# A change to a kernel

A Trainium2 kernel in raw Bass for eight cores. Each change is traced through the code before it is run; then its result is given, and at the end why.

## The inputs

From the reference program:

~~~python
kernel_name = 'mk_seq_preln_d1_jaxref_1024_152cb6'
def setup_inputs(seed: int = 0):
    np.random.seed(seed)
    _w = jnp.asarray
    def _L0_attn_setup():
        import jax, jax.numpy as jnp
        import numpy as np
        HEADS = 16
        DIM_HEAD = 64
        EPS = 1e-08
        key = jax.random.key(seed)
        ks = jax.random.split(key, 5)
        B, N, D = (2, 2048, 1024)
        inner = HEADS * DIM_HEAD
        return {'x': jax.random.normal(ks[0], (B, N, D), jnp.float32), 'Wq': jax.random.normal(ks[1], (D, inner), jnp.float32) * D ** (-0.5), 'Wkv': jax.random.normal(ks[2], (D, 2 * inner), jnp.float32) * D ** (-0.5), 'Wo': jax.random.normal(ks[3], (inner, D), jnp.float32) * inner ** (-0.5), 'bo': jax.random.normal(ks[4], (D,), jnp.float32) * 0.02}
    _L0_attn_in = _L0_attn_setup()
    def _L0_ffn_setup():
        import jax, jax.numpy as jnp
        import numpy as np
        B, S, D, H, E = (4, 2048, 1024, 2048, 8)
        key = jax.random.key(seed)
        ks = jax.random.split(key, 8)
        scale = 0.02
        return {'x': jax.random.normal(ks[0], (B, S, D), dtype=jnp.float32), 'Wr': jax.random.normal(ks[1], (D, E), dtype=jnp.float32) * scale, 'br': jnp.zeros((E,), dtype=jnp.float32), 'W1': jax.random.normal(ks[2], (E, D, H), dtype=jnp.float32) * scale, 'b1': jnp.zeros((E, H), dtype=jnp.float32), 'W2': jax.random.normal(ks[3], (E, H, D), dtype=jnp.float32) * scale, 'b2': jnp.zeros((E, D), dtype=jnp.float32)}
    _L0_ffn_in = _L0_ffn_setup()
    _d = {
        "L0_attn_x": _L0_attn_in["x"],
        "L0_attn_Wq": _L0_attn_in["Wq"],
        "L0_attn_Wkv": _L0_attn_in["Wkv"],
        "L0_attn_Wo": _L0_attn_in["Wo"],
        "L0_attn_bo": _L0_attn_in["bo"],
        "L0_ffn_Wr": _L0_ffn_in["Wr"],
        "L0_ffn_br": _L0_ffn_in["br"],
        "L0_ffn_W1": _L0_ffn_in["W1"],
        "L0_ffn_b1": _L0_ffn_in["b1"],
        "L0_ffn_W2": _L0_ffn_in["W2"],
        "L0_ffn_b2": _L0_ffn_in["b2"],
    }
    _x0 = _d["L0_attn_x"]
    _d["L0_attn_x"] = jax.random.normal(jax.random.fold_in(jax.random.key(seed), 1), (8, 4096, 1024), dtype=_x0.dtype)
    del _x0
    return _d
~~~

## The kernel

This version passes the check below. Parts that the changes do not touch are left out, as marked.

~~~python
import numpy as np
import ml_dtypes
import concourse.bass as bass
import concourse.mybir as mybir
from concourse.bass_utils import run_bass_kernel_spmd
from concourse.bass_core_rust import IndirectOffsetOnAxis
from contextlib import ExitStack
F32 = mybir.dt.float32
BF16 = mybir.dt.bfloat16
I32 = mybir.dt.int32
AF = mybir.ActivationFunctionType
ALU = mybir.AluOpType
AX = mybir.AxisListType
N, DM, NHEAD, DH, NE, HFF = 4096, 1024, 16, 64, 8, 2048
NT, NG = 32, 8
EPS_LN = 1e-5
# ... lines 17 to 25 stand in the diff
W1C, W2C = 4 * HFF + 16, 8 * DM + DM
PIECES = 4
XC = DM + DM // 2
SKIP = 16384.0
class Steps:
    def __init__(self, eng, sem):
        self.eng, self.sem, self.n = eng, sem, 0
    def done(self, inst):
        inst.then_inc(self.sem, 1)
        self.n += 1
    def wait(self):
        self.eng.wait_ge(self.sem, self.n)
class Room:
    def __init__(self, nc, base):
        self.nc, self.base, self.here = nc, base, 0
    def at(self, offset):
        self.here = offset
    def put(self, name, shape, dtype):
        size = 4 if dtype in (F32, I32) else 2
        for n in shape[1:]:
            size *= n
        t = self.nc.alloc_sbuf_tensor_at(name, shape, dtype, offset=self.base + self.here)
        self.here += (size + 31) // 32 * 32
        assert self.here <= 2 * ROOM, name
        return t
def table_columns():
    at, out = 0, {}
    for name, n in (("first", NE), ("place", NE), ("k128", NT), ("iota_b", 128), ("iota_a", NTL), ("start", NTL),
                    ("inner", NTL), ("part", 1), ("piece", NRUN * PIECES), ("tile1", NT)):
        out[name] = (at, at + n)
        at += n
    return out, at
TAB, TABC = table_columns()
ROOM = 101888
def build_program(debug=False):
# ... lines 61 to 66 left out
    x_in = din("x_in", [N, DM])
    wq = din("wq", [DM, DM])
    wkv = din("wkv", [DM, 2 * DM])
    wo = din("wo", [DM, DM])
    bo_b = din("bo_b", [128, DM])
    wr = din("wr", [DM, NE])
    br_b = din("br_b", [128, NE])
    w1 = din("w1", [NE, DM, HFF])
    b1_l = din("b1_l", [NE, 128, 16])
    w2 = din("w2", [NE, HFF, DM])
    b2_b = din("b2_b", [NE, 128, DM])
    tri_in = din("tri", [128, 2, 128], BF16)
    before_in = din("before", [128, 128], BF16)
    all1_in = din("all1", [128, 128], BF16)
    tab_in = din("tab", [128, TABC])
    ident_in = din("ident", [128, 128], BF16)
    y_out = nc.dram_tensor("y_out", [N, DM], F32, kind="ExternalOutput").ap()
    kv_hbm = dscr("kv_hbm", [8, 128, NG, KVC], BF16)
# ... lines 85 to 88 left out
    sem = lambda name: ctx.enter_context(nc.semaphore(name))
    sb = lambda *a: ctx.enter_context(nc.sbuf_tensor(*a))
    ident = sb("ident_s", [128, 128], BF16)
    tri = sb("tri_s", [128, 2, 128], BF16)
    before = sb("before_s", [128, 128], BF16)
    all1 = sb("all1_s", [128, 128], BF16)
    tab_sb = sb("tab_sb", [128, TABC], F32)
    tab = lambda name: tab_sb[:, TAB[name][0]:TAB[name][1]]
    bo_sb = sb("bo_sb", [128, DM], F32)
    br_sb = sb("br_sb", [128, NE], F32)
# ... lines 99 to 107 left out
    where = Room(nc, nc.sbuf_base - 2 * ROOM)
    where.at(0)
    wo_bf = where.put("wo_bf", [128, 8, DM], BF16)
    attn_tm = where.put("attn_tm", [128, RING, 4, 128], BF16)
    attn_fm = where.put("attn_fm", [128, 2, 8, 128], BF16)
    x2_sb = where.put("x2_sb", [128, 4, DM], F32)
    xn2_tm = where.put("xn2_tm", [128, 4, DM], BF16)
# ... lines 115 to 117 left out
    bn1_sb = where.put("bn1_sb", [128, 2, 12], F32)
    mv1_sb = where.put("mv1_sb", [128, 2, 2], F32)
    var1_sb = where.put("var1_sb", [128, 2], F32)
    rstd1_sb = where.put("rstd1_sb", [128, 2], F32)
    mr1_sb = where.put("mr1_sb", [128, 2], F32)
    bn2_sb = where.put("bn2_sb", [128, 4, 12], F32)
    mv2_sb = where.put("mv2_sb", [128, 4, 2], F32)
    var2_sb = where.put("var2_sb", [128, 4], F32)
    rstd2_sb = where.put("rstd2_sb", [128, 4], F32)
    mr2_sb = where.put("mr2_sb", [128, 4], F32)
    tail_end = where.here
    wkv_bf = where.put("wkv_bf", [128, 8, 2 * DM], BF16)
# ... lines 130 to 140 stand in the diff
    w1_odd = where.put("w1_odd", [128, W1C], F32)
    w2_odd = where.put("w2_odd", [128, W2C], F32)
    where.at(max(where.here, tail_end))
    w1_even = where.put("w1_even", [128, W1C], F32)
    w2_even = where.put("w2_even", [128, W2C], F32)
    xT_sb = where.put("xT_sb", [128, 2, 8, 128], BF16)
    h_buf = where.put("h_buf", [128, 2, 16, 128], BF16)
    routing_at = where.here
# ... lines 149 to 183 left out
    routing_end = where.here
    for i in range(3):
        rows[i] = where.put("row%d" % i, [128, XC], F32)
    where.at(routing_at)
    for i in range(3, NROW):
        rows[i] = where.put("row%d" % i, [128, XC], F32)
    y_tmp = where.put("y_tmp", [128, 2, DM], F32)
    assert where.here <= routing_end
    w1_run, w2_run = (w1_even, w1_odd), (w2_even, w2_odd)
    PS01 = ctx.enter_context(nc.psum_tensor("PS01", [128, 2, 2, 512], F32))
    PO = ctx.enter_context(nc.psum_tensor("PO", [128, 2, 4, 128], F32))
    PA = ctx.enter_context(nc.psum_tensor("PA", [128, 512], F32))
    PB = ctx.enter_context(nc.psum_tensor("PB", [128, 512], F32))
    BANK = (PA[:], PB[:])
    TURN = (PA[:].bitcast(BF16), PB[:].bitcast(BF16))
# ... lines 199 to 212 stand in the diff
    s_var1, s_rstd1, s_xn, s_ones = sem("s_var1"), sem("s_rstd1"), sem("s_xn"), sem("s_ones")
    s_f, s_fc = sem("s_f"), sem("s_fc")
    s_s, s_exp, s_msk, s_o, s_nrm = (sem("s_" + n) for n in ("s", "exp", "msk", "o", "nrm"))
    s_xbo = sem("s_xbo")
    s_var2, s_rstd2, s_xn2 = sem("s_var2"), sem("s_rstd2"), sem("s_xn2")
    s_sub, s_pe, s_hot, s_rk = (sem("s_" + n) for n in ("sub", "pe", "hot", "rk"))
    s_wix, s_idp, s_id, s_ids, s_gp, s_g, s_gs = (sem("s_" + n) for n in ("wix", "idp", "id", "ids", "gp", "g", "gs"))
    s_xp, s_xc, s_h1, s_h, s_y, s_ya, s_yb = (sem("s_" + n) for n in ("xp", "xc", "h1", "h", "y", "ya", "yb"))
    NS = NG * 8
# ... lines 222 to 239 stand in the diff
        for i in range(4):
            out += [("turn", t + i + 1, 0)] if i < 3 else []
            out += [("out", t + i, 0), ("out", t + i, 1)]
        route = [("turn2", t, 0)]
        for i in range(4):
            route += [("turn2", t + i + 1, 0)] if i < 3 else []
            route += [("route", t + i, 0)]
        return out, route
    fills, fill_no = [], {}
    def number(item):
        fill_no[item] = len(fills)
        fills.append(item)
# ... lines 252 to 276 stand in the diff
                    room_left += per_unit + edge.get(here, 0)
                n = here
# ... lines 279 to 293 stand in the diff
                put(act_at, n + 2, "rstd2", a // 4)
                put(sp_at, n + 2, "x2", a // 4)
# ... lines 296 to 313 stand in the diff
            n += 1 if r == 0 else PIECES
            n += RUN - 1 if r < t // RUN else t % RUN
        return 16 * n
# ... lines 317 to 334 stand in the diff
        store_xn2(e, NG - 1)
        for i in range(NROW):
            e.wait_ge(s_out[i], 16 * (NTL // NROW))
    def transfer(e, what, a):
        if what == "x":
            load_x(e, a)
        elif what == "xb":
            load_xb(e, a)
        elif what == "x2":
            store_x2(e, a)
# ... lines 345 to 385 stand in the diff
                    ).then_inc(s_x2st, 16)
    def store_xn2(e, qc):
        e.wait_ge(s_xn2, 4 * (qc + 1))
        e.dma_start(row_hbm[qc * 512:(qc + 1) * 512, DM:XC].bitcast(BF16).rearrange("(t p) d -> p t d", p=128),
                    xn2_tm[:]).then_inc(s_xn2st, 16)
    def wait_stage_b(e):
        e.wait_ge(s_fc, len(fills))
        e.wait_ge(s_x2st, 16 * NG)
# ... lines 394 to 406 stand in the diff
            n = CONVERT_FROM + i * (CONVERT_TO - CONVERT_FROM) // (NE * 24)
            if n >= unit0[8 * qc + 8] - 8:
                add_bias(e, qc)
                qc += 1
            e.wait_ge(s_s, 2 * n)
            convert(e, i // 24, i % 24)
        for qc in range(qc, NG):
            add_bias(e, qc)
        for table, at, bias in ((w1_hbm, 4 * HFF, b1_l), (w2_hbm, 8 * DM, b2_b)):
            e.dma_start(table.rearrange("(e p) c -> p e c", p=128)[:, :, at:], bias.rearrange("e p c -> p e c")
# ... lines 417 to 419 left out
        e.wait_ge(s_x2st, 16 * NG)
        e.wait_ge(s_xn2st, 16 * NG)
# ... lines 422 to 430 left out
        for t in range(NTL):
# ... lines 432 to 444 left out
                wh, wb, ws = (w1_hbm, w1_run, s_w1) if j < 2 else (w2_hbm, w2_run, s_w2)
                for k in (j % 2 * 2, j % 2 * 2 + 1):
                    fetch_piece(e, wh, wb, r, k, ws)
            if t % RUN < RUN - 1:
                e.wait_ge(s_ya, 2 * (t + 1))
                fetch_changed(e, w2_hbm, w2_run, t + 1, s_w2, last_row)
            e.wait_ge(s_yb, 2 * (t + 1))
# ... lines 452 to 457 stand in the diff
            to, rows_in = w1_hbm[sl, i * HFF // 2:(i + 1) * HFF // 2], w1[ex, i * 128:(i + 1) * 128, :]
        else:
            i -= 8
            to, rows_in = w2_hbm[sl, i * DM // 2:(i + 1) * DM // 2], w2[ex, i * 128:(i + 1) * 128, :]
# ... lines 462 to 468 stand in the diff
        e.indirect_dma_start(rows[t % NROW][:], None, row_hbm, IndirectOffsetOnAxis(gidx[:, t:t + 1], 0)
                             ).then_inc(s_row[t % NROW], 16)
    def fetch_changed(e, src, dst, t, landing, last_row):
        par = t // RUN % 2
        e.indirect_dma_start(dst[par][:], None, src, IndirectOffsetOnAxis(widx[:, t:t + 1], 0),
                             bounds_check=last_row, oob_is_err=False).then_inc(landing[par], 16)
    def fetch_piece(e, src, dst, r, k, landing):
        c = src.shape[1] // PIECES
        e.indirect_dma_start(dst[r % 2][:, k * c:(k + 1) * c], None, src.rearrange("r (k c) -> (r k) c", k=PIECES),
                             IndirectOffsetOnAxis(pidx[:, r, k:k + 1], 0)).then_inc(landing[r % 2], 16)
    def tensor_prog(e):
        def fill(k, i):
            what, a, j = fills[k]
            if i == 0:
                if what == "xturn":
                    e.wait_ge(s_xn, a + 1)
                elif what == "v":
                    e.wait_ge(s_fc, fill_no["xturn", a, 0] + 1)
                elif what in ("k", "q"):
                    e.wait_ge(s_fc, fill_no["xturn", 4 * a + 3, 0] + 1)
                elif what == "turn":
                    e.wait_ge(s_nrm, 8 * (a // 4) + 8)
                elif what == "out":
                    e.wait_ge(s_fc, fill_no["turn", a, 0] + 1)
                elif what == "turn2":
# ... lines 494 to 511 stand in the diff
                m = e.matmul(bank, attn_fm[:, a % 2, i, :], wo_bf[:, i, j * 512:(j + 1) * 512],
                             start=i == 0, stop=i == 7)
            elif what == "turn2":
                m = e.transpose(turned, xn2_tm[:, a % 4, at], ident[:])
            elif what == "route":
# ... lines 517 to 558 stand in the diff
            if n < NU:
# ... lines 560 to 566 stand in the diff
            if n >= LAG:
                weighted(n - LAG)
        for part in TAIL:
            for k in part:
                for i in range(8):
                    fill(k, i)
        e.wait_ge(s_hot, 1)
        hot = hot_bf[:].rearrange("p e t -> p (e t)")
        e.matmul(RK[:, 0:NE * NT], before[:], hot, start=True, stop=True)
        e.matmul(RK[:, NE * NT:2 * NE * NT], all1[:], hot, start=True, stop=True).then_inc(s_rk, 1)
# ... lines 577 to 586 left out
        def turn_rows(t):
# ... lines 588 to 590 left out
            xn = rows[t % NROW][:, DM:XC].bitcast(BF16)
            for dc in range(8):
                i = e.transpose(TURN[0][:, dc * 128:(dc + 1) * 128],
                                xn[:, dc * 128:(dc + 1) * 128], ident[:])
            i.then_inc(s_xp, 1)
        turn_rows(0)
        for t in range(NTL):
            par = t // RUN % 2
            w1_t = w1_run[par][:, 0:4 * HFF].bitcast(BF16).rearrange("p (c h) -> p c h", h=HFF)
            w2_t = w2_run[par][:, 0:8 * DM].bitcast(BF16).rearrange("p (c d) -> p c d", d=DM)
            e.wait_ge(s_xc, t + 1)
            e.wait_ge(s_w1[par], landed(t))
            for hc in range(16):
                if t and hc % 4 == 0:
                    e.wait_ge(s_h, 16 * (t - 1) + hc + 4)
                for dc in range(8):
                    i = e.matmul(H1[hc // 4][:, hc % 4 * 128:(hc % 4 + 1) * 128], w1_t[:, dc, hc * 128:(hc + 1) * 128],
                                 xT_sb[:, t % 2, dc, :], start=dc == 0, stop=dc == 7)
# ... lines 609 to 612 left out
            e.wait_ge(s_w2[par], landed(t))
            if t == 0:
                e.wait_ge(s_gs, 1)
            for half in range(2):
                if t:
                    e.wait_ge(s_ya, 2 * (t - 1) + half + 1)
                for hc in range(16):
                    if half == 0 and hc % 4 == 0:
                        e.wait_ge(s_h, 16 * t + hc + 4)
                    i = e.matmul(PV[half], h_buf[:, t % 2, hc, :], w2_t[:, hc, half * 512:(half + 1) * 512],
                                 start=hc == 0, stop=hc == 15)
# ... lines 624 to 635 stand in the diff
            own.wait()
            e.tensor_scalar_add(var1_sb[:], mv1_sb[:, :, 1], EPS_LN).then_inc(s_var1, 1)
        def norm1(p):
# ... lines 639 to 677 stand in the diff
                e.tensor_copy(xn2_fm[:, a % 2], turned).then_inc(s_fc, 1)
            elif what == "out":
                sl = slice(j * 512, (j + 1) * 512)
                e.wait_ge(s_xbo, a + 1)
                e.tensor_add(x2_sb[:, a % 4, sl], bank, x2_sb[:, a % 4, sl]).then_inc(s_fc, 1)
                e.wait_ge(s_fc, k + 1)
                own.done(e.bn_stats(bn2_sb[:, a % 4, j * 6:j * 6 + 6], x2_sb[:, a % 4, sl]))
                if j:
# ... lines 686 to 691 stand in the diff
            e.tensor_scalar_add(var2_sb[:], mv2_sb[:, :, 1], EPS_LN).then_inc(s_var2, 1)
        def norm2(t):
            qc, qt = t // 4, t % 4
            if qt == 0:
                e.wait_ge(s_rstd2, qc + 1)
                own.done(e.scalar_tensor_tensor(mr2_sb[:], mv2_sb[:, :, 0], -1.0, rstd2_sb[:], ALU.mult, ALU.mult))
                own.wait()
                if qc:
                    e.wait_ge(s_xn2st, 16 * qc)
            e.tensor_scalar(xn2_tm[:, qt, :], x2_sb[:, qt, :], rstd2_sb[:, qt:qt + 1], mr2_sb[:, qt:qt + 1],
                            ALU.mult, ALU.add).then_inc(s_xn2, 1)
        def masks(n):
            u, kb, d = units[n]
            e.wait_ge(s_exp, n + 1)
            p = pT_sb[:, n % NPT, :, d * 128:(d + 1) * 128]
            e.tensor_mul(p, p, tri[:]).then_inc(s_msk, 1)
        def normalize(u):
            e.wait_ge(s_o, unit0[u + 1])
            den = o_den[:].rearrange("p (h q) -> p h q", h=2)
            own.done(e.tensor_scalar_add(den, PO[:, :, :, 64], EPS_ATT))
            own.wait()
            own.done(e.reciprocal(o_rec[:], o_den[:]))
            own.wait()
            if u >= RING:
                e.wait_ge(s_f, fill_no["turn", 4 * ((u - RING) // 8) + 3, 0] + 1)
# ... lines 717 to 734 stand in the diff
            if n < NU and on_diagonal(n):
                masks(n)
            for what, a in dve_at.get(n, ()):
                if what == "take":
                    take(a)
                elif what == "stat1":
                    stat1(a)
                elif what == "norm1":
                    norm1(a)
                elif what == "var2":
                    var2()
                elif what == "norm2":
# ... lines 747 to 760 left out
        own.done(e.scalar_tensor_tensor(cand_sb[:], sub_sb[:], 0.0,
                                        tab("first").unsqueeze(1).to_broadcast([128, NT, NE]),
# ... lines 763 to 823 left out
        e.tensor_scalar(planes[:, :, 1, :], onehot_a[:], tab("part"), None, ALU.mult).then_inc(s_idp, 1)
# ... lines 825 to 833 left out
        own.done(e.tensor_scalar(trow_sb[:], texp_sb[:, 1:NTL + 1], 128.0, tab("part"), ALU.mult, ALU.add))
# ... lines 835 to 875 left out
        for t in range(NTL):
            if t + 1 < NTL:
                copy_rows(t + 1)
            par = t // RUN % 2
            e.wait_ge(s_w2[par], landed(t))
            b2 = w2_run[par][:, 8 * DM:W2C]
            x2 = rows[t % NROW][:, 0:DM]
            for half in range(2):
                sl = slice(half * 512, (half + 1) * 512)
                e.wait_ge(s_y, 2 * t + half + 1)
                e.tensor_add(y_tmp[:, t % 2, sl], PV[half], b2[:, sl]).then_inc(s_ya, 1)
                e.wait_ge(s_ya, 2 * t + half + 1)
                e.scalar_tensor_tensor(x2[:, sl], y_tmp[:, t % 2, sl], gate_sb[:, t:t + 1], x2[:, sl],
                                       ALU.mult, ALU.add).then_inc(s_yb, 1)
    def scalar_prog(e):
        own = Steps(e, s_act)
        def rstd1(p):
            e.wait_ge(s_var1, p + 1)
            own.done(e.activation(rstd1_sb[:], var1_sb[:], AF.Ln))
            own.wait()
            e.activation(rstd1_sb[:], rstd1_sb[:], AF.Exp, scale=-0.5).then_inc(s_rstd1, 1)
        def rstd2(qc):
            e.wait_ge(s_var2, qc + 1)
# ... lines 899 to 905 stand in the diff
            e.wait_ge(s_s, 2 * (n + 1))
            if n >= NPT:
                e.wait_ge(s_o, n - NPT + 1)
            e.activation(pT_sb[:, n % NPT, :, d * 128:512], PS01[:, n % 2, :, d * 128:512], AF.Exp
                         ).then_inc(s_exp, 1)
            for what, a in act_at.get(n, ()):
                if what == "rstd1":
                    rstd1(a)
                elif what == "rstd2":
                    rstd2(a)
        e.wait_ge(s_o, NU)
# ... lines 917 to 919 left out
        rstd2(NG - 1)
        e.wait_ge(s_sub, 1)
        e.activation(pe_sb[:], sub_sb[:], AF.Exp).then_inc(s_pe, 1)
        for t in range(NTL):
            par = t // RUN % 2
            b1 = w1_run[par][:, 4 * HFF:W1C]
            e.wait_ge(s_w1[par], landed(t))
# ... lines 927 to 941 left out
def _get_nc(debug=False):
    key = bool(debug)
    if key not in _NC_CACHE:
        _NC_CACHE[key] = build_program(debug=debug)
    return _NC_CACHE[key]
def _prep_inputs(inputs):
    g = {k: np.asarray(v) for k, v in inputs.items()}
    x = np.ascontiguousarray(g["L0_attn_x"], dtype=np.float32)
    wq = np.ascontiguousarray(g["L0_attn_Wq"], dtype=np.float32)
    wkv = np.ascontiguousarray(g["L0_attn_Wkv"], dtype=np.float32)
    wo = np.ascontiguousarray(g["L0_attn_Wo"], dtype=np.float32)
    bo = np.ascontiguousarray(g["L0_attn_bo"], dtype=np.float32)
    wr = np.ascontiguousarray(g["L0_ffn_Wr"], dtype=np.float32)
# ... lines 955 to 959 left out
    bo_b = np.ascontiguousarray(np.broadcast_to(bo[None, :], (128, DM)))
    br_b = np.ascontiguousarray(np.broadcast_to(br[None, :], (128, NE)))
    b1_l = np.ascontiguousarray(b1.reshape(NE, 16, 128).transpose(0, 2, 1))
    b2_b = np.ascontiguousarray(np.broadcast_to(b2[:, None, :], (NE, 128, DM)))
    p = np.arange(128)
    bf = ml_dtypes.bfloat16
    tri = np.repeat((p[None, None, :] >= p[:, None, None]), 2, axis=1).astype(bf)
    before = (p[:, None] < p[None, :]).astype(bf)
    all1 = np.ones((128, 128), dtype=bf)
    tile = np.arange(NTL, dtype=np.float32)
    col = dict(first=NE - np.arange(NE), place=np.arange(NE) * RUN * 128, k128=np.arange(NT) * 128,
               iota_b=np.arange(128), iota_a=tile, start=tile * 128, inner=(tile % RUN != 0) | (tile == 0),
               part=p[:, None], piece=np.tile(np.arange(PIECES), NRUN), tile1=np.arange(NT) + 1)
# ... lines 973 to 975 left out
    ident = np.eye(128, dtype=bf)
    shared = dict(wq=wq, wkv=wkv, wo=wo, bo_b=bo_b, wr=wr, br_b=br_b,
                  w1=w1, b1_l=b1_l, w2=w2, b2_b=b2_b,
                  tri=np.ascontiguousarray(tri), before=before, all1=all1, tab=tab, ident=ident)
    in_maps = []
    for b in range(8):
        m = dict(shared)
        m["x_in"] = np.ascontiguousarray(x[b])
        in_maps.append(m)
    return in_maps
def kernel(**inputs):
    in_maps = _prep_inputs(inputs)
# ... lines 988 to 991 left out
~~~

## The check

Each version is built for the chip and then run in the instruction-level simulator with its race detector on. The run must end, and the outputs must be finite and agree with the reference within bounds. A version can fail by a data race, a semaphore race, a deadlock, NaN or inf, wrong values, a read of memory that it has not written, or a refusal by the build. The simulator fills memory that was never written with NaN and refuses most reads of bytes that still belong to an earlier tile.

## Change 1, to the kernel above

~~~diff
--- before.py
+++ after.py
@@ -17,9 +17,9 @@
 EPS_ATT = 1e-8
 VP = 66
 NPT = 6
-RING = 10
+RING = 14
 KVC = 512 + 8 * VP
-NKS = 3
+NKO, NQ = 3, 3
 RUN, NTL = 5, 40
 NRUN = NTL // RUN
 NROW = 5
@@ -130,11 +130,11 @@
     wq_bf = where.put("wq_bf", [128, 8, DM], BF16)
     x_g = where.put("x_g", [128, 2, DM], F32)
     xn_tm = where.put("xn_tm", [128, 2, DM], BF16)
-    xn_fm = where.put("xn_fm", [128, 4, 8, 128], BF16)
-    kv_buf = where.put("kv_buf", [128, 2, NG, KVC], BF16)
-    q_buf = where.put("q_buf", [128, 2, 8, 512], BF16)
-    k_stage = where.put("k_stage", [128, NKS, 512], BF16)
-    v_stage = where.put("v_stage", [128, 8, 4, 2 * VP], BF16)
+    xn_fm = where.put("xn_fm", [128, 2, 4, 8, 128], BF16)
+    kv_buf = where.put("kv_buf", [128, 2, NG - 1, KVC], BF16)
+    q_buf = where.put("q_buf", [128, NQ, 512], BF16)
+    k_own = where.put("k_own", [128, NKO, 512], BF16)
+    v_own = where.put("v_own", [128, 8, 4, 2 * VP], BF16)
     pT_sb = where.put("pT_sb", [128, NPT, 2, 512], BF16)
     attention_end = where.here
     where.at(0)
@@ -199,14 +199,15 @@
     PV = (PO[:, 0].rearrange("p a b -> p (a b)"), PO[:, 1].rearrange("p a b -> p (a b)"))
     RK = PB
     H1 = (PS01[:, 0, 0, :], PS01[:, 0, 1, :], PS01[:, 1, 0, :], PS01[:, 1, 1, :])
-    s_cst, s_wr, s_wkv, s_wq, s_wo = (sem("s_" + n) for n in ("cst", "wr", "wkv", "wq", "wo"))
-    s_xg, s_xb = sem("s_xg"), sem("s_xb")
+    s_idt, s_cst, s_wr, s_wo = (sem("s_" + n) for n in ("idt", "cst", "wr", "wo"))
+    s_wq, s_wk, s_wv = ([sem("s_%s%d" % (n, i)) for i in range(2)] for n in ("wq", "wk", "wv"))
+    s_xg, s_xb, s_x0 = sem("s_xg"), sem("s_xb"), [sem("s_x0a"), sem("s_x0b")]
     s_kv = [sem("s_kv0"), sem("s_kv1")]
     s_w1, s_w2 = [sem("s_w1a"), sem("s_w1b")], [sem("s_w2a"), sem("s_w2b")]
     s_w1pre, s_w2pre = sem("s_w1pre"), sem("s_w2pre")
     s_row = [sem("s_row%d" % i) for i in range(NROW)]
-    s_kv0st, s_vst = sem("s_kv0st"), sem("s_vst")
-    s_kst = [sem("s_kst%d" % i) for i in range(NKS)]
+    s_vst = [sem("s_vst0"), sem("s_vst1")]
+    s_kst = [sem("s_kst%d" % i) for i in range(NKO)]
     s_x2st, s_xn2st, s_cv = sem("s_x2st"), sem("s_xn2st"), sem("s_cv")
     s_out = [sem("s_out%d" % i) for i in range(NROW)]
     s_dve, s_act = sem("s_dve"), sem("s_act")
@@ -222,18 +223,28 @@
     unit0, units = [], []
     for u in range(NS):
         unit0.append(len(units))
-        units += [(u, 4 * (u // 8) + d, d) for d in range(4)] + [(u, kb, 0) for kb in range(4 * (u // 8))]
+        units += [(u, kb, 0) for kb in range(4 * (u // 8))] + [(u, 4 * (u // 8) + d, d) for d in range(4)]
     unit0.append(len(units))
     NU = len(units)
     LAG = 3
     def on_diagonal(n):
-        return n - unit0[units[n][0]] < 4
-    def before_attention(c):
-        t = 4 * c
-        values = [("v", t + i // 2, i % 2) for i in range(8)]
-        head = [("xturn", t, 0), ("xturn", t + 1, 0)] + values[:2]
-        rest = [("xturn", t + 2, 0), ("xturn", t + 3, 0)] + values[2:]
-        return head, rest, [("k", c, f) for f in range(8)] + [("q", c, f) for f in range(8)]
+        return n >= unit0[units[n][0] + 1] - 4
+    def during(c):
+        todo = []
+        for f in range(8):
+            nq, nf = (c, f + 1) if f < 7 else (c + 1, 0)
+            if nq < NG:
+                todo += [(f - 0.2, ("q", nq, nf)), (f + 0.1, ("k", nq, nf))]
+        for i in range(4):
+            todo.append((i + 0.4 if c else 0.7 * i + 0.6, ("v", 4 * c + i, 1)))
+            if c < NG - 1:
+                todo.append(((0.6 if c else 2.6) + 0.8 * i, ("xturn", 4 * c + 4 + i, 0)))
+                todo.append(((4.1 + i if c else 5.3 + 0.5 * i), ("v", 4 * c + 4 + i, 0)))
+            if c:
+                t = 4 * c - 4 + i
+                todo += [(0.3 + 1.1 * i, ("turn", t, 0)), (0.7 + 1.1 * i, ("out", t, 0)), (0.8 + 1.1 * i, ("out", t, 1)),
+                         (5.3 + 0.6 * i, ("turn2", t, 0)), (5.7 + 0.6 * i, ("route", t, 0))]
+        return [item for at, item in sorted(todo, key=lambda x: x[0])]
     def after_attention(c):
         t = 4 * c
         out = [("turn", t, 0)]
@@ -252,25 +263,44 @@
         return fill_no[item]
     def weight(item):
         return 27 if item[0] in ("v", "k", "q", "out") else 8
-    START = [number(item) for part in before_attention(0) for item in part]
+    START = [number(item) for item in [("xturn", t, 0) for t in range(4)] + [("v", t, 0) for t in range(4)]
+             + [("q", 0, 0), ("k", 0, 0)]]
     pe_at, dve_at, act_at, sp_at = {}, {}, {}, {}
     def put(where_at, n, what, arg):
         where_at.setdefault(n, []).append((what, arg))
+    taken_at = {}
+    def inputs(item):
+        before_it = {"v": "xturn", "out": "turn", "route": "turn2"}
+        return fill_no[before_it[item[0]], item[1], 0] if item[0] in before_it else None
+    def layer_norm(n, p):
+        put(dve_at, n, "stat1", p)
+        put(act_at, n + 2, "rstd1", p)
+        put(dve_at, n + 3, "norm1", p)
+        if p < NT // 2 - 1:
+            put(sp_at, n + 4, "x", p + 1)
+    put(sp_at, 2, "x", 2)
+    put(sp_at, 6, "constants", 0)
+    layer_norm(5, 2)
     for qc in range(NG):
         n0, n1 = unit0[8 * qc], unit0[8 * qc + 8]
-        head, rest, last = before_attention(qc + 1) if qc < NG - 1 else ([], [], [])
-        out, route = after_attention(qc - 1) if qc else ([], [])
-        todo = head + out + rest + route + last
-        share = 1 if qc < NG - 1 else 0.6
+        todo = during(qc)
+        share = 1 if qc < NG - 1 else 0.9
         edge = {unit0[8 * qc + f] + LAG: 13.5 for f in range(8)}
         total = sum(weight(item) for item in todo)
         per_unit = (total - 13.5 * 8 * share) / (share * (n1 - n0 - (8 if qc else 0)))
         first = {("turn", 4 * qc - 4, 0): n0 + LAG + 2}
+        if qc == 0:
+            first["xturn", 4, 0] = 9
         here, room_left = n0, per_unit
         for item in todo:
             if here < first.get(item, n0):
                 here, room_left = first[item], per_unit + edge.get(first[item], 0)
             k = number(item)
+            while room_left <= 0 and here < n1 - 1:
+                here += 1
+                room_left += per_unit + edge.get(here, 0)
+            if here + 1 in edge and max(taken_at.get(k - 2, 0), taken_at.get(inputs(item), 0)) >= here:
+                here, room_left = here + 1, room_left + per_unit + edge[here + 1]
             for i in range(8):
                 while room_left <= 0 and here < n1 - 1:
                     here += 1
@@ -279,15 +309,11 @@
                 put(pe_at, n, k, i)
                 room_left -= weight(item) / 8
             put(dve_at, n, "take", k)
+            taken_at[k] = n
             what, a, j = item
-            if what == "xturn" and a % 4 == 1 or what == "k" and j == 3 and qc < NG - 2:
-                p = a // 2 + 1 if what == "xturn" else 2 * a + 2
-                put(dve_at, n, "stat1", p)
-                put(act_at, n + 2, "rstd1", p)
-                put(dve_at, n + 3, "norm1", p)
-                if p < NT // 2 - 1:
-                    put(sp_at, n + 4, "x", p + 1)
-                if what == "xturn":
+            if what == "xturn" and a % 2 and a < NT - 1:
+                layer_norm(n, a // 2 + 1)
+                if a % 4 == 1:
                     first["xturn", a + 1, 0] = n + 4
             if what == "out" and a % 4 == 3 and j == 1:
                 put(dve_at, n, "var2", a // 4)
@@ -296,18 +322,26 @@
                 for i in range(4):
                     put(dve_at, n + 3 + i, "norm2", a - 3 + i)
                     first["turn2", a - 3 + i, 0] = n + 4 + i
-                put(sp_at, n + 8, "xn2", a // 4)
-                put(sp_at, n + 8, "xb", a // 4 + 1)
+                put(sp_at, n + 10, "xn2", a // 4)
+                put(sp_at, max(n + 11, unit0[8 * qc + 6]), "xb", a // 4 + 1)
+            if what == "k" and a < NG - 1:
+                put(sp_at, n + 2, "k", (a, j))
+            if what == "v" and a % 4 == 3 and a // 4 < NG - 1:
+                put(sp_at, n + 2, "v", (a // 4, j))
+            if what == "q":
+                assert n < unit0[8 * a + j], (item, n)
             if what == "k":
-                put(sp_at, n + 1, "k", (a, j))
-            if what == "v" and a % 4 == 3 and j == 1:
-                put(sp_at, n + 1, "v", a // 4)
+                assert n < unit0[8 * a + j + 1] - 4, (item, n)
+            if what == "v":
+                assert n < unit0[8 * (a // 4) + 4 * j + 1] - 4 + LAG, (item, n)
     for u in range(8, NS):
-        put(sp_at, unit0[u - 1] + LAG + 1, "kv", u)
+        put(sp_at, unit0[u - 1] - 4 + LAG + 1, "kv", u)
     TAIL = [[number(item) for item in part] for part in after_attention(NG - 1)]
-    side = lambda u: 0 if u < 8 else (u + 1) % 2
+    side = lambda u: u % 2
     def kv_loads(u):
-        return sum(side(w) == side(u) for w in range(8, u + 1))
+        return (u - 8) // 2 + 1
+    def key_stores(slot, m):
+        return sum(w % NKO == slot for w in range(min(m, 8 * (NG - 1))))
     def landed(t):
         n = 0
         for r in range(t // RUN % 2, t // RUN + 1, 2):
@@ -317,18 +351,13 @@
     NCV = 24 * NE + 2
     CONVERT_FROM, CONVERT_TO = unit0[8], unit0[60]
     def sync_prog(e):
-        load_x(e, 0)
-        for dst, src in ((ident, ident_in), (tri, tri_in), (before, before_in), (all1, all1_in),
-                         (tab_sb, tab_in), (bo_sb, bo_b), (br_sb, br_b)):
-            e.dma_start(dst[:], src).then_inc(s_cst, 16)
-        load_x(e, 1)
-        load_xb(e, 0)
-        load_x(e, 2)
-        e.wait_ge(s_fc, START[-1] + 1)
-        e.wait_ge(s_ones, 1)
-        e.dma_start(kv_hbm[:, :, 0, :].rearrange("f p c -> p f c"), kv_buf[:, 0]).then_inc(s_kv0st, 16)
-        load_x(e, 3)
-        for n in range(NU + LAG + 9):
+        load_first(e, 0)
+        e.dma_start(ident[:], ident_in).then_inc(s_idt, 16)
+        e.dma_start(tri[:], tri_in).then_inc(s_idt, 16)
+        load_first(e, 1)
+        store_k(e, 0, 0)
+        store_v(e, 0, 0)
+        for n in range(NU + LAG + 11):
             for what, a in sp_at.get(n, ()):
                 transfer(e, what, a)
         store_x2(e, NG - 1)
@@ -345,41 +374,46 @@
         elif what == "xn2":
             store_xn2(e, a)
         elif what == "k":
-            c, f = a
-            m = 8 * (c - 1) + f
-            e.wait_ge(s_fc, fill_no["k", c, f] + 1)
-            e.dma_start(kv_hbm[f, :, c, 0:512], k_stage[:, m % NKS, :]).then_inc(s_kst[m % NKS], 16)
+            store_k(e, *a)
         elif what == "v":
-            e.wait_ge(s_fc, fill_no["v", 4 * a + 3, 1] + 1)
-            e.dma_start(kv_hbm[:, :, a, 512:KVC].rearrange("f p c -> p f c"),
-                        v_stage[:].rearrange("p f t c -> p f (t c)")).then_inc(s_vst, 16)
+            store_v(e, *a)
         elif what == "kv":
             load_kv(e, a)
+        elif what == "constants":
+            for dst, src in ((br_sb, br_b), (bo_sb, bo_b), (tab_sb, tab_in), (before, before_in), (all1, all1_in)):
+                e.dma_start(dst[:], src).then_inc(s_cst, 16)
+    def store_k(e, c, f):
+        m = 8 * c + f
+        e.wait_ge(s_fc, fill_no["k", c, f] + 1)
+        e.dma_start(kv_hbm[f, :, c, 0:512], k_own[:, m % NKO, :]).then_inc(s_kst[m % NKO], 16)
+    def store_v(e, c, half):
+        fs = slice(4 * half, 4 * half + 4)
+        e.wait_ge(s_ones, 1)
+        e.wait_ge(s_fc, fill_no["v", 4 * c + 3, half] + 1)
+        e.dma_start(kv_hbm[fs, :, c, 512:KVC].rearrange("f p c -> p f c"),
+                    v_own[:, fs].rearrange("p f t c -> p f (t c)")).then_inc(s_vst[half], 16)
+    def load_first(e, pair):
+        e.dma_start(x2_sb[:, 2 * pair:2 * pair + 2, :],
+                    x_in[pair * 256:(pair + 1) * 256, :].rearrange("(t p) d -> p t d", p=128)).then_inc(s_x0[pair], 16)
     def load_x(e, pair):
-        if pair:
+        if pair > 2:
             e.wait_ge(s_xn, 2 * pair)
         e.dma_start(x_g[:], x_in[pair * 256:(pair + 1) * 256, :].rearrange("(t p) d -> p t d", p=128)
                     ).then_inc(s_xg, 16)
     def load_xb(e, qc):
-        if qc:
-            e.wait_ge(s_x2st, 16 * qc)
-            e.wait_ge(s_xn2, 4 * qc)
+        e.wait_ge(s_x2st, 16 * qc)
+        e.wait_ge(s_xn2, 4 * qc)
         e.dma_start(x2_sb[:], x_in[qc * 512:(qc + 1) * 512, :].rearrange("(t p) d -> p t d", p=128)
                     ).then_inc(s_xb, 16)
     def load_kv(e, u):
         qc, fc, par = u // 8, u % 8, side(u)
-        if u == 9:
-            e.wait_ge(s_s, 2 * unit0[8])
-            e.wait_ge(s_o, unit0[8])
-        elif u > 9:
-            e.wait_ge(s_s, 2 * unit0[u - 1])
-            e.wait_ge(s_o, unit0[u - 1])
-        if fc == 0:
-            e.wait_ge(s_kv0st, 16)
-            for i in range(NKS):
-                e.wait_ge(s_kst[i], 16 * ((8 * qc - i + NKS - 1) // NKS))
-            e.wait_ge(s_vst, 16 * qc)
-        e.dma_start(kv_buf[:, par, 0:qc + 1, :], kv_hbm[fc, :, 0:qc + 1, :]).then_inc(s_kv[par], 16)
+        if u >= 10:
+            e.wait_ge(s_s, 2 * (unit0[u - 1] - 4))
+            e.wait_ge(s_o, unit0[u - 1] - 4)
+        slot = (u - 8) % NKO
+        e.wait_ge(s_kst[slot], 16 * key_stores(slot, u - 7))
+        e.wait_ge(s_vst[fc // 4], 16 * qc)
+        e.dma_start(kv_buf[:, par, 0:qc, :], kv_hbm[fc, :, 0:qc, :]).then_inc(s_kv[par], 16)
     def store_x2(e, qc):
         e.wait_ge(s_fc, fill_no["out", 4 * qc + 3, 1] + 1)
         e.dma_start(row_hbm[qc * 512:(qc + 1) * 512, 0:DM].rearrange("(t p) d -> p t d", p=128), x2_sb[:]
@@ -394,13 +428,14 @@
         e.wait_ge(s_xn2st, 16 * NG)
     def gpsimd_prog(e):
         e.dma_start(wr_bf[:], wr.rearrange("(dc p) e -> p dc e", p=128)).then_inc(s_wr, 16)
-        for dc in range(8):
-            e.dma_start(wkv_bf[:, dc, :], wkv[dc * 128:(dc + 1) * 128, :]).then_inc(s_wkv, 16)
-        for dc in range(8):
-            e.dma_start(wq_bf[:, dc, :], wq[dc * 128:(dc + 1) * 128, :]).then_inc(s_wq, 16)
-        for dc in range(8):
-            e.dma_start(wo_bf[:, dc, :], wo[dc * 128:(dc + 1) * 128, :]).then_inc(s_wo, 16)
-        e.wait_ge(s_cst, 112)
+        for half in range(2):
+            load_weights(e, wkv_bf, wkv, DM + 512 * half, s_wv[half])
+            load_weights(e, wq_bf, wq, 512 * half, s_wq[half])
+            load_weights(e, wkv_bf, wkv, 512 * half, s_wk[half])
+        for half in range(2):
+            load_weights(e, wo_bf, wo, 512 * half, s_wo)
+        e.wait_ge(s_cst, 80)
+        e.wait_ge(s_xn, 4)
         add_bias(e, 0)
         qc = 1
         for i in range(NE * 24):
@@ -452,6 +487,9 @@
             e.indirect_dma_start(y_out, IndirectOffsetOnAxis(sidx[:, t:t + 1], 0),
                                  rows[t % NROW][:, 0:DM], None,
                                  bounds_check=last_token, oob_is_err=False).then_inc(s_out[t % NROW], 16)
+    def load_weights(e, dst, src, column, landing):
+        cs = slice(column, column + 512)
+        e.dma_start(dst[:, :, cs], src[:, cs].rearrange("(dc p) c -> p dc c", p=128)).then_inc(landing, 16)
     def convert(e, ex, i):
         sl = slice(ex * 128, (ex + 1) * 128)
         if i < 8:
@@ -462,7 +500,11 @@
         e.dma_start(to.bitcast(BF16).rearrange("p (s h) -> p s h", h=512),
                     rows_in.rearrange("p (s h) -> p s h", h=512)).then_inc(s_cv, 16)
     def add_bias(e, qc):
-        e.wait_ge(s_xb, 16 * (qc + 1))
+        if qc:
+            e.wait_ge(s_xb, 16 * qc)
+        else:
+            e.wait_ge(s_x0[0], 16)
+            e.wait_ge(s_x0[1], 16)
         for qt in range(4):
             e.tensor_tensor(x2_sb[:, qt, :], x2_sb[:, qt, :], bo_sb[:], ALU.add).then_inc(s_xbo, 1)
     def fetch_rows(e, t):
@@ -494,18 +536,22 @@
                     e.wait_ge(s_xn2, a + 1)
                 elif what == "route":
                     e.wait_ge(s_fc, fill_no["turn2", a, 0] + 1)
+                if a == 0 and what in ("q", "k") and j % 4 == 0:
+                    e.wait_ge((s_wq if what == "q" else s_wk)[j // 4], 16)
+                if a == 0 and what == "v":
+                    e.wait_ge(s_wv[j], 16)
                 if k >= 2:
                     e.wait_ge(s_fc, k - 1)
             bank, turned, at = BANK[k % 2], TURN[k % 2][:, i * 128:(i + 1) * 128], slice(i * 128, (i + 1) * 128)
             if what == "xturn":
-                m = e.transpose(turned, xn_tm[:, a % 2, at], ident[:])
+                m = e.transpose(turned, xn_tm[:, a % 2, at] if a >= 4 else xn2_tm[:, a, at], ident[:])
             elif what == "v":
-                m = e.matmul(bank, xn_fm[:, a % 4, i, :], wkv_bf[:, i, DM + j * 512:DM + (j + 1) * 512],
+                m = e.matmul(bank, xn_fm[:, a // 4 % 2, a % 4, i, :], wkv_bf[:, i, DM + j * 512:DM + (j + 1) * 512],
                              start=i == 0, stop=i == 7)
             elif what == "k":
-                m = e.matmul(bank, wkv_bf[:, i, j * 128:(j + 1) * 128], xn_fm[:, :, i, :], start=i == 0, stop=i == 7)
+                m = e.matmul(bank, wkv_bf[:, i, j * 128:(j + 1) * 128], xn_fm[:, a % 2, :, i, :], start=i == 0, stop=i == 7)
             elif what == "q":
-                m = e.matmul(bank, wq_bf[:, i, j * 128:(j + 1) * 128], xn_fm[:, :, i, :], start=i == 0, stop=i == 7)
+                m = e.matmul(bank, wq_bf[:, i, j * 128:(j + 1) * 128], xn_fm[:, a % 2, :, i, :], start=i == 0, stop=i == 7)
             elif what == "turn":
                 m = e.transpose(turned, attn_tm[:, (8 * (a // 4) + i) % RING, a % 4, :], ident[:])
             elif what == "out":
@@ -517,42 +563,46 @@
                 m = e.matmul(bank[:, 0:NE], xn2_fm[:, a % 2, i, :], wr_bf[:, i, :], start=i == 0, stop=i == 7)
             if i == 7:
                 m.then_inc(s_f, 1)
-        e.wait_ge(s_cst, 112)
+        e.wait_ge(s_idt, 32)
         for k in START:
-            if k == fill_no["v", 0, 0]:
-                e.wait_ge(s_wkv, 128)
-            if k == fill_no["q", 0, 0]:
-                e.wait_ge(s_wq, 128)
             for i in range(8):
                 fill(k, i)
         def scores(n):
             u, kb, d = units[n]
-            qc, fc, par = u // 8, u % 8, side(u)
-            chunk, at = fc if u < 8 else kb // 4, kb % 4 * 128
+            qc, fc = u // 8, u % 8
+            at = kb % 4 * 128
             if n == unit0[u]:
                 e.wait_ge(s_fc, fill_no["q", qc, fc] + 1)
                 if u >= 8:
-                    e.wait_ge(s_kv[par], 16 * kv_loads(u))
+                    e.wait_ge(s_kv[side(u)], 16 * kv_loads(u))
+            if n == unit0[u + 1] - 4:
+                e.wait_ge(s_fc, fill_no["k", qc, fc] + 1)
+            keys = k_own[:, u % NKO, at:at + 128] if on_diagonal(n) else kv_buf[:, side(u), kb // 4, at:at + 128]
             if n >= 2:
                 e.wait_ge(s_exp, n - 1)
             for h2 in range(2):
                 hs = slice(h2 * 64, h2 * 64 + 64)
-                e.matmul(PS01[:, n % 2, h2, d * 128:512], kv_buf[hs, par, chunk, at:at + 128],
-                         q_buf[hs, qc % 2, fc, d * 128:512], start=True, stop=True).then_inc(s_s, 1)
+                e.matmul(PS01[:, n % 2, h2, d * 128:512], keys[hs], q_buf[hs, u % NQ, d * 128:512],
+                         start=True, stop=True).then_inc(s_s, 1)
         def weighted(n):
             u, kb, d = units[n]
-            chunk, at = u if u < 8 else kb // 4, 512 + kb % 4 * 2 * VP
+            fc = u % 8
+            if on_diagonal(n):
+                values = v_own[:, fc, d, :]
+            else:
+                values = kv_buf[:, side(u), kb // 4, 512 + kb % 4 * 2 * VP:512 + (kb % 4 + 1) * 2 * VP]
+            if n == unit0[u + 1] - 4:
+                e.wait_ge(s_fc, fill_no["v", u // 8 * 4 + 3, fc // 4] + 1)
             e.wait_ge(s_exp, n + 1)
             if on_diagonal(n):
                 e.wait_ge(s_msk, 4 * u + d + 1)
             if n == unit0[u] and u:
                 e.wait_ge(s_nrm, u)
             for h2 in range(2):
-                v = kv_buf[:, side(u), chunk, at + h2 * VP:at + h2 * VP + 65]
                 for qt in range(d, 4):
-                    i = e.matmul(PO[:, h2, qt, 0:65], pT_sb[:, n % NPT, h2, qt * 128:(qt + 1) * 128], v,
-                                 start=n == unit0[u] and qt == 0, stop=n == unit0[u + 1] - 1,
-                                 skip_group_check=True)
+                    i = e.matmul(PO[:, h2, qt, 0:65], pT_sb[:, n % NPT, h2, qt * 128:(qt + 1) * 128],
+                                 values[:, h2 * VP:h2 * VP + 65], start=n == unit0[u] and qt == 0,
+                                 stop=n == unit0[u + 1] - 1, skip_group_check=True)
             i.then_inc(s_o, 1)
         e.wait_ge(s_ones, 1)
         for n in range(NU + LAG):
@@ -560,7 +610,7 @@
                 scores(n)
             for k, i in pe_at.get(n, ()):
                 if k == fill_no["out", 0, 0] and i == 0:
-                    e.wait_ge(s_wo, 128)
+                    e.wait_ge(s_wo, 32)
                 if k == fill_no["route", 0, 0] and i == 0:
                     e.wait_ge(s_wr, 16)
                 fill(k, i)
@@ -624,12 +674,15 @@
                 i.then_inc(s_y, 1)
     def vector_prog(e):
         own = Steps(e, s_dve)
-        first_values = kv_buf[:, 0, :, 512:KVC].rearrange("p f (t c) -> p f t c", t=4)
         def stat1(p):
-            e.wait_ge(s_xg, 16 * (p + 1))
+            x = x2_sb[:, 2 * p:2 * p + 2] if p < 2 else x_g
+            if p < 2:
+                e.wait_ge(s_x0[p], 16)
+            else:
+                e.wait_ge(s_xg, 16 * (p - 1))
             for i in range(2):
                 for half in range(2):
-                    own.done(e.bn_stats(bn1_sb[:, i, half * 6:half * 6 + 6], x_g[:, i, half * 512:(half + 1) * 512]))
+                    own.done(e.bn_stats(bn1_sb[:, i, half * 6:half * 6 + 6], x[:, i, half * 512:(half + 1) * 512]))
             own.wait()
             for i in range(2):
                 own.done(e.bn_aggr(mv1_sb[:, i, :], bn1_sb[:, i, :]))
@@ -639,39 +692,38 @@
             e.wait_ge(s_rstd1, p + 1)
             own.done(e.scalar_tensor_tensor(mr1_sb[:], mv1_sb[:, :, 0], -1.0, rstd1_sb[:], ALU.mult, ALU.mult))
             own.wait()
-            if p:
+            x, xn = (x2_sb[:, 2 * p:2 * p + 2], xn2_tm[:, 2 * p:2 * p + 2]) if p < 2 else (x_g, xn_tm)
+            if p >= 3:
                 e.wait_ge(s_f, fill_no["xturn", 2 * p - 1, 0] + 1)
             for i in range(2):
-                e.tensor_scalar(xn_tm[:, i, :], x_g[:, i, :], rstd1_sb[:, i:i + 1], mr1_sb[:, i:i + 1],
+                e.tensor_scalar(xn[:, i, :], x[:, i, :], rstd1_sb[:, i:i + 1], mr1_sb[:, i:i + 1],
                                 ALU.mult, ALU.add).then_inc(s_xn, 1)
         def take(k):
             what, a, j = fills[k]
             bank, turned = BANK[k % 2], TURN[k % 2]
             e.wait_ge(s_f, k + 1)
             if what == "xturn":
-                if a >= 4:
-                    e.wait_ge(s_f, fill_no["q", a // 4 - 1, 7] + 1)
-                e.tensor_copy(xn_fm[:, a % 4], turned).then_inc(s_fc, 1)
+                if a >= 8:
+                    e.wait_ge(s_f, fill_no["k", a // 4 - 2, 7] + 1)
+                e.tensor_copy(xn_fm[:, a // 4 % 2, a % 4], turned).then_inc(s_fc, 1)
             elif what == "v":
                 c = a // 4
-                to = v_stage[:] if c else first_values
-                if c >= 2:
-                    e.wait_ge(s_vst, 16 * (c - 1))
-                e.tensor_copy(to[:, 4 * j:4 * j + 4, a % 4, :].rearrange("p f (h c) -> p f h c", h=2)[:, :, :, 0:64],
-                              bank.rearrange("p (f h c) -> p f h c", f=4, h=2)).then_inc(s_fc, 1)
+                if c:
+                    e.wait_ge(s_o, unit0[8 * c - 4 + 4 * j])
+                    e.wait_ge(s_vst[j], 16 * c)
+                to = v_own[:, 4 * j:4 * j + 4, a % 4, :].rearrange("p f (h c) -> p f h c", h=2)[:, :, :, 0:64]
+                e.tensor_copy(to, bank.rearrange("p (f h c) -> p f h c", f=4, h=2)).then_inc(s_fc, 1)
             elif what == "k":
-                if a == 0:
-                    to = kv_buf[:, 0, j, 0:512]
-                else:
-                    m = 8 * (a - 1) + j
-                    if m >= NKS:
-                        e.wait_ge(s_kst[m % NKS], 16 * (m // NKS))
-                    to = k_stage[:, m % NKS, :]
-                e.tensor_copy(to, bank).then_inc(s_fc, 1)
+                m = 8 * a + j
+                if m >= NKO:
+                    e.wait_ge(s_s, 2 * unit0[m - NKO + 1])
+                    e.wait_ge(s_kst[m % NKO], 16 * key_stores(m % NKO, m))
+                e.tensor_copy(k_own[:, m % NKO, :], bank).then_inc(s_fc, 1)
             elif what == "q":
-                if a >= 2:
-                    e.wait_ge(s_s, 2 * unit0[8 * (a - 1)])
-                e.tensor_scalar_mul(q_buf[:, a % 2, j, :], bank, DH ** -0.5).then_inc(s_fc, 1)
+                m = 8 * a + j
+                if m >= NQ:
+                    e.wait_ge(s_s, 2 * unit0[m - NQ + 1])
+                e.tensor_scalar_mul(q_buf[:, m % NQ, :], bank, DH ** -0.5).then_inc(s_fc, 1)
             elif what == "turn":
                 e.tensor_copy(attn_fm[:, a % 2], turned).then_inc(s_fc, 1)
             elif what == "turn2":
@@ -686,6 +738,8 @@
                     own.wait()
                     own.done(e.bn_aggr(mv2_sb[:, a % 4, :], bn2_sb[:, a % 4, :]))
             elif what == "route":
+                if a == 0:
+                    e.wait_ge(s_cst, 80)
                 e.tensor_tensor(lg_sb[:, a, :], bank[:, 0:NE], br_sb[:], ALU.add).then_inc(s_fc, 1)
         def var2():
             own.wait()
@@ -717,18 +771,15 @@
             rec = o_rec[:].rearrange("p (h q) -> p h q", h=2).unsqueeze(3).to_broadcast([128, 2, 4, 64])
             out = attn_tm[:, u % RING].rearrange("p q (h c) -> p h q c", h=2)
             e.tensor_tensor(out, PO[:, :, :, 0:64], rec, ALU.mult).then_inc(s_nrm, 1)
-        stat1(0)
-        norm1(0)
         for b in range(2):
-            e.memset(first_values[:, :, :, b * VP + 64:(b + 1) * VP], 1.0)
-            i = e.memset(v_stage[:, :, :, b * VP + 64:(b + 1) * VP], 1.0)
+            i = e.memset(v_own[:, :, :, b * VP + 64:(b + 1) * VP], 1.0)
         i.then_inc(s_ones, 1)
-        e.wait_ge(s_cst, 112)
+        for p in range(2):
+            stat1(p)
+            norm1(p)
+        e.wait_ge(s_idt, 32)
         for k in START:
             take(k)
-            if fills[k][0] == "xturn" and fills[k][1] in (1, 3):
-                stat1(fills[k][1] // 2 + 1)
-                norm1(fills[k][1] // 2 + 1)
         for n in range(NU + LAG):
             if n >= LAG and n - LAG + 1 == unit0[units[n - LAG][0] + 1]:
                 normalize(units[n - LAG][0])
@@ -899,7 +950,7 @@
             own.done(e.activation(rstd2_sb[:], var2_sb[:], AF.Ln))
             own.wait()
             e.activation(rstd2_sb[:], rstd2_sb[:], AF.Exp, scale=-0.5).then_inc(s_rstd2, 1)
-        for p in range(3):
+        for p in range(2):
             rstd1(p)
         for n in range(NU):
             u, kb, d = units[n]
~~~

### Trace

1. Hunks in order.
- Constants: RING 10→14; NKS becomes NKO=3, NQ=3.
- SBUF: xn_fm doubled, kv_buf holds NG-1 chunks, q_buf has 3 slots of 512, k_own and v_own replace the stages.
- Semaphores: s_idt, pairs s_wq/s_wk/s_wv, s_x0, pair s_vst; s_kv0st goes.
- Units: diagonal blocks now come last. `during`, the schedule loop, START and sp_at are rewritten.
- sync_prog: load_first into x2_sb, store_k/store_v, load_kv.
- gpsimd: load_weights, add_bias. PE, DVE and ACT: matching waits.

2. Space, per partition. Old: xn_fm 8192, kv_buf 2·8·1040·2=33280 (KVC=512+528=1040), q_buf 16384, k_stage 3072, v_stage 8·4·132·2=8448; sum 69376. New: 16384+29120+3072+3072+8448=60096, down 9280. RING adds 4·256·4=4096 to attn_tm, which lies in the tail area. Net total is down 5184, while w1_odd starts at 0 and `max(where.here, tail_end)` moves w1_even by at most 4096. W1C+W2C=8208+9216=17424 words=69696 bytes. tail_end: wo_bf 16384 + attn_tm 14336 + attn_fm 4096 + x2 16384 + xn2_tm 8192 = 59392 plus omitted lines and statistics. If tail_end stays under 69696, w1_even does not move; xn2_fm (4096) and small tensors give about 64–65 KiB at most. The room limit is 203776, and attention_end adds 32768 wkv, 16384 wq, 8192 x_g, 4096 xn_tm, 60096, and pT 12288: 133824+about 64500=198300. It fits with several KiB.

3. Lifetime overlap: w1_odd and w2_odd cover bytes 0..69695, over the enlarged tail; w1_even and w2_even cover the next region. The early w1_even fetch sits in omitted lines behind ACT's printed `e.wait_ge(s_o, NU)`; the fetches into w1_odd follow `wait_stage_b`, whose printed part waits s_fc at len(fills), s_x2st, and is followed by s_xn2st. Does an early w1_even fetch hit something still live? The region of w1_even was attention-only before, and ACT's wait for s_o at NU covers the last weighted. kv loads are consumed by then. Stores from k_own and v_own finish before load_kv of chunk 7, which PE consumes. This closes.

4. Startup. Sync loads pairs 0 and 1 to x2_sb, ident, tri. DVE does memset, then stat1(0), norm1(0), stat1(1), norm1(1). ACT's first loop does rstd1(0), rstd1(1). var1_sb reuse: stat1(1) writes var1 after norm1(0) waited s_rstd1 ≥1. Norm1 for p<2 writes xn2_tm; fill xturn a<4 reads `xn2_tm[:, a, at]` after s_xn ≥ a+1. The next xn2_tm writer, norm2(0), waits s_rstd2, which follows all of chunk 0's outs; those follow START fills through s_fc. Closed.

5. START has 10 fills: xturn 0–3 (k 0–3), v 0–3 j=0 (4–7), q, k (8, 9). Sync next blocks on store_k(0,0), then store_v(0,0), requiring s_fc 10 and 8 and s_ones; none depends on later sync work. gpsimd: weight DMAs then `e.wait_ge(s_cst, 80)`; constants are issued by sync at n=6. Item at n=2 is load_x(2): no wait as `pair > 2` fails; x_g is first used there. Five constant DMAs give 80. s_idt: two give 32. Does a wait on tri follow? masks run on DVE after its s_idt wait. Route's br_sb waits s_cst on DVE. add_bias on gpsimd waited it for bo_sb. The tab and before/all1 users come late: DVE saw s_cst; PE's before[:] matmul follows s_hot from DVE, transitively ordered.

6. add_bias(0) writes x2_sb: waits s_xn 4 (norm1 reads completed; bn_stats earlier own-waited) and s_x0. Closed. For qc≥1, s_xb 16·qc: one load per qc from 1, count matches. load_xb waits s_x2st 16·qc and s_xn2 4·qc.

7. x_g lifecycle: load_x(3) waits s_xn 6, which is norm1(2)'s two increments (4+2). stat1(p) waits 16(p-1): p=2 gives 16, first load. norm1(3) writes xn_tm waiting xturn 5: `2p-1`=5. norm1(2) has no reader before it. Pairs: layer_norm is called at p=2, and from odd xturns a=5→3 ... a=29→15; a=31 excluded. Pairs 3..15 all come after their predecessor. xturn 4 needs s_xn 5, norm1(2) at n=8; `first["xturn",4,0]=9`. DVE at n handles masks, dve_at then; PE at n=9 waits for DVE n=8. DVE n=8 waits ACT rstd1 at n=7, which ACT does after exp 7, needing scores 7 earlier than PE n=9. No cycle. xturn a+1 for a%4==3 uses next chunk, later by order.

8. Unit order, qc=0: each u has 4 diagonal units, d=0..3; start at n==unit0[u], qt==0: bank clear then. For u≥8 the first is (kb 0, d 0), covering qt 0–3. The h2 halves lie in separate banks. Stop at last. The old first diagonal d=0 likewise covers all. Masks: 4u+d+1 still matches, as on-diagonal units come in order d 0..3. PT partial columns d*128:512 are consistent with qt≥d.

9. k_own slots. Take k m waits s_s 2·unit0[m-2], all score matmuls of unit m-3, and stores key_stores(slot, m). For slot 0, m=3: one store (w=0). Last chunk not stored: min with 56. Stores scheduled at n+2 for a<7, (0,0) at startup. Could a sync-order cycle arise: DVE takes k m, needing the store of m-3, behind a sync "kv" wait or "x2" item? The store sits at its own n+2. kv u sits at unit0[u-1]-4+LAG+1=unit0[u-1], needing s_o at unit0[u-1]-4 and s_kst key_stores(slot, u-7), i.e. keys w≤u-8, stored about eight units earlier. Items on sp are sorted by n, so each waits for work at an index not later. For (0,f): k for f taken near f-0.9 of its unit, after unit f-3 scores; fine.

10. load_kv(u) reads chunks 0..qc-1 of head fc. Required: keys for (c,fc), c≤qc-1; the last is m=u-8. Slot (u-8)%3, count key_stores(slot,u-7) includes w=u-8. But other chunks' keys for fc, m=u-16, land in slot (u-16)%3, a different slot. Is that store waited for? k_own reuse: take of m=u-13 waited the store of u-16 on DVE (slot count), and its s_fc led to the store of u-13, and so on; the chain u-13→u-10→u-7 is past. Store u-13 issues after s_fc of take u-13. Sync issues load u only after it issued store u-13, having waited s_fc for that take. Closed. Values wait 16·qc on half fc//4: chunk c's stores 0..qc-1. Count per half one per chunk, c=0 half 0 at startup, half 1 by sp_at. Values of half 1 for chunk qc-1 come early in it; good.

11. v_own overwrite, c≥1, half j: `s_o >= unit0[8c-4+4j]`. For j=0 that is weighted through u=8c-5, the last of heads 0–3 in chunk c-1. For j=1, unit0[8c], all. V j=0 of the next chunk is at 4.1+ in chunk c: the take must find head 3 weighted; DVE blocked meanwhile must not hold normalize or masks that PE needs. In chunk c=1 take is at unit index ≥ 4.1/8 nominal, and `edge` bookkeeping skews slightly: 0.1 of a head unit in chunk 0 is 0.4 unit, whereas weighted of head 3 ends at PE n=unit0[4]-1+LAG. In chunk 0, j=0 is keyed 5.3, comfortably later. In chunk c≥1, 4.1 means about 0.1·(4c+4) units after unit0[8c+4], i.e. 0.8 for c=1, below LAG 3. But is the wait a deadlock? At DVE index n, take k waits s_o for weighted at PE n' = unit0[..]-1+3 > n. PE proceeds to n' unless blocked on s_fc k-1 from fill k+2, or s_msk of a later unit: weighted(n'-3) needs mask of unit n'-3, whose DVE index is before n. Normalize runs first at n+3. Fill k+2 placed before n' in PE would block.

12. The builder weighs this: edge grants 13.5 budget at unit0+LAG, and fills are capped by per_unit. For c=1, weights: total = 8q+8k+8v =24·27=648, xturn 32, turn 32, out 8·27=216, turn2 32, route 32: 992; minus 108 =884 over 64-8=56 units: 15.8 per unit. A fill of 27 takes nearly two units. Position 4.1 on the priority list is only order, not time; cumulative weight before ("v",8,0) needs summing: keys below 4.1: q at -.2..3.8 (5: 135), k .1..3.1 (4: 108; 4.1 ties after, since v vs k insertion: k f=4 was inserted earlier, so 5: 135), v1 at .4..3.4 (108), xturn 0.6,1.4,2.2,3.0 (32), turn .3,1.4,2.5,3.6 (32), out .7,.8,1.8,1.9,2.9,3.0,4.0,(4.1 ties after): 189. Sum 631. Time about unit 4 starts at n0+32 of 64: budget there ≈ 15.8·33+13.5·4≈575, less the lost budget at the `first` jumps (turn at n0+5). So it begins near unit 36–40: fill v needs index ≥34 or so. Take after +2 units, beyond 35=32-1+LAG+1. The margin is positive. For later chunks per_unit shrinks but outs scale alike.

13. `max(taken_at...) >= here` near edges pushes fills out of normalize's unit, guarding DVE order. The asserts for q, k and v bind at build; their exact numbers cannot be completed by hand, but q f at f-0.2 of its preceding item mirrors a tuned list.

14. q_buf: take waits scores of m-3. At key f-0.2, which is q of head f+1, this refers to unit f-2 completed. attn_tm RING 14: normalize u≥14 waits turn of chunk (u-14)//8: u=14 → chunk 0, turn 3, at key 3.6 in chunk 1, i.e. roughly head 11; done well before. u=22 alike. With s_nrm for u=8c+7 needed by PE at the next unit. No cycle.

15. xn_fm: take xturn a≥8 waits k of chunk a//4-2, head 7. q(c,7), v of that chunk come earlier than k(c,7) in number order: v(c,3,1) is at 3.4 (2.7 for c=0), q(c,7) at 5.8, k at 6.1. Covered, as PE completes in order.

16. Forecast: the riskiest access is load_kv's DRAM read of chunks whose key stores signal on other slots; it is closed by the DVE wait `s_kst[m % NKO]` in the chained k takes. The remaining exposure is the schedule's deadlock margin around the v_own takes, which the estimate leaves open by a few units. A pass is expected.

Verdict before the run: it passes the check (chance of passing: 75 in 100).

### Result

The version passed the check. It also gave the right result on a Trainium2 chip.

## Why change 1 passed

A near version deadlocked:

~~~text
DeadlockException: Deadlock detected!
simulate(): machine quiescent with 5 timeline(s) still parked — deadlock:
  Core 0: DVE waits for PE, PE waits for DVE.
  Core 0: DVE is stuck at I-6150 (EventSemaphore, just before kernel.py:755): s_o (Sem151) is 87 and must be >= 88. PE I-10640 (Matmult, kernel.py:593) would add 1, but comes 9 instructions after I-10631, where PE is stuck; 1064 more instructions would add to it.
  Core 0: PE is stuck at I-10631 (EventSemaphore, just before kernel.py:553): s_fc (Sem147) is 83 and must be >= 85. DVE I-6160 (TensorCopy, kernel.py:705) would add 1, but comes 10 instructions after I-6150, where DVE is stuck; 300 more instructions would add to it.
[cut]
~~~

From that version to this one:

~~~diff
--- before.py
+++ after.py
@@ -269,4 +269,8 @@
     def put(where_at, n, what, arg):
         where_at.setdefault(n, []).append((what, arg))
+    taken_at = {}
+    def inputs(item):
+        before_it = {"v": "xturn", "out": "turn", "route": "turn2"}
+        return fill_no[before_it[item[0]], item[1], 0] if item[0] in before_it else None
     def layer_norm(n, p):
         put(dve_at, n, "stat1", p)
@@ -293,4 +297,9 @@
                 here, room_left = first[item], per_unit + edge.get(first[item], 0)
             k = number(item)
+            while room_left <= 0 and here < n1 - 1:
+                here += 1
+                room_left += per_unit + edge.get(here, 0)
+            if here + 1 in edge and max(taken_at.get(k - 2, 0), taken_at.get(inputs(item), 0)) >= here:
+                here, room_left = here + 1, room_left + per_unit + edge[here + 1]
             for i in range(8):
                 while room_left <= 0 and here < n1 - 1:
@@ -301,4 +310,5 @@
                 room_left -= weight(item) / 8
             put(dve_at, n, "take", k)
+            taken_at[k] = n
             what, a, j = item
             if what == "xturn" and a % 2 and a < NT - 1:
~~~

The place that could break is the edge where one unit's weighted sum ends and DVE normalizes it. In DVE's loop `normalize(...)` stands before the takes of the same index, and it waits `e.wait_ge(s_o, unit0[u + 1])`. In PE's loop the fills of an index stand before `weighted(n - LAG)`. So at n = unit0[f] + LAG - 1, PE runs its fills and only then the last weighted step that normalize, at the same index in DVE's loop, needs. A fill k there opens with `e.wait_ge(s_fc, k - 1)`, or with a wait for its input's copy. If that copy was placed at the normalize index or after, DVE cannot reach it.

The near version shows this. DVE was at s_o 87, needing 88; PE was held in a fill at s_fc 83, needing 85, nine instructions before the matmul that adds to s_o. The next TensorCopy that adds to s_fc came ten instructions after DVE's wait. 88 is unit0[15], that is 32 + 7 · 8, the end of unit 14, so the place is chunk 1's last edge.

The added lines record `taken_at[k] = n`, first advance `here` to where the fill will really start, and then, `if here + 1 in edge and max(...) >= here`, move it past the edge. The max covers the copies behind both waits: that of fill k - 2 and, for `v`, `out` and `route`, that of `inputs(item)`.

The trace in hindsight. The forecast was right. Step 13 held the deciding line but gave it one sentence and no trace; step 11 met the cycle ("Fill k+2 placed before n' in PE would block") and tied it to v_own takes, while DVE's wait in the message, an s_o of 87 against 88 at an edge, is the one in `normalize`.

Step 2 is conditional, not false: w1_even stays where it was only if tail_end is at most 69696. The kernel has `where.at(max(where.here, tail_end))`, which runs after w1_odd and w2_odd, so it compares 69696 with tail_end; the step's sum of about 64–65 KiB is a guess over left-out lines.

False, step 11: "blocked on s_fc k-1 from fill k+2". A fill k waits for an s_fc of k - 1, so fill k + 2 waits for k + 1. Step 12's sum is right: 135 + 135 + 108 + 32 + 32 + 189 is 631.

The result settles step 13's uncomputed asserts and step 16's open margin.

To carry over. When work is placed by a computed schedule on two in-order engines that wait on each other, check at each edge that nothing the first engine runs before its signal needs a copy that the second engine places at or after its wait for that signal.
